# A change to a kernel

A Trainium2 kernel in raw Bass. Each change is traced through the code before it is run; then its result is given, and at the end why.

## The inputs

From the reference program:

~~~python
kernel_name = 'mk_flamingo_gated_d1_seqx_r4_c88f54'
~~~

The reference program's inputs, by name, type and shape:

~~~text
x: float32 [32, 112, 256]
ctx_1024: float32 [32, 375, 256]
g_xattn: float32 [1]
g_ffn: float32 [1]
L0_xattn_Wq: float32 [256, 256]
L0_xattn_bq: float32 [256]
L0_xattn_Wk: float32 [256, 256]
L0_xattn_bk: float32 [256]
L0_xattn_Wv: float32 [256, 256]
L0_xattn_bv: float32 [256]
L0_xattn_Wo: float32 [256, 256]
L0_xattn_bo: float32 [256]
L0_xattn_w1: float32 [64, 3]
L0_xattn_b1: float32 [64]
L0_xattn_w2: float32 [64, 64]
L0_xattn_b2: float32 [64]
L0_xattn_w3: float32 [1, 64]
L0_xattn_b3: float32 [1]
L0_ffn_w_gate: float32 [1024, 256]
L0_ffn_w_up: float32 [1024, 256]
L0_ffn_w_down: float32 [256, 1024]
~~~

## The kernel

This version passes the check below. Parts that the changes do not touch are left out, as marked.

~~~python
import math
from contextlib import ExitStack
import concourse.bass as bass
from concourse import mybir
F32 = mybir.dt.float32
BF16 = mybir.dt.bfloat16
ALU = mybir.AluOpType
ACT = mybir.ActivationFunctionType
AX = mybir.AxisListType
B, SQ, SK, D = 32, 112, 375, 256
H, DK = 16, 16
P = 128
C = D // P
HG = P // DK
KC = 3
KR = SK // KC
VW = 32
F = 1024
FC = F // P
DH = 64
LOG_T_MIN, LOG_T_MAX = math.log(0.1), math.log(10.0)
EPS = 1e-5
ROUND = 1.5 * 2.0 ** 23
FLT_MAX = 3.4028234663852886e38
PARTS = 3
K_STACK = [0, 1, 2, 0, 1, 0]
STACK = len(K_STACK) * DK
MROW = STACK
# ... lines 29 to 35 stand in the diff
    with es:
        def sb(name, shape, dt=F32):
            return es.enter_context(nc.sbuf_tensor(name, shape, dt))
        def ps(name, shape, dt=F32):
            return es.enter_context(nc.psum_tensor(name, shape, dt))
        def sem(name):
            return es.enter_context(nc.semaphore(name))
        wq, wk, wv, wo = (sb(f"w{n}_sb", [P, C, D]) for n in "qkvo")
        bq, bk = sb("bq_sb", [P, C]), sb("bk_sb", [P, C])
        bv, bo = sb("bv_sb", [P, D]), sb("bo_sb", [P, D])
        w1b = sb("w1b_sb", [P, 3, DH])
        w2t, w3b = sb("w2t_sb", [DH, DH]), sb("w3b_sb", [DH, P])
        b1, b2, b3 = sb("b1_sb", [DH, 1]), sb("b2_sb", [DH, 1]), sb("b3_sb", [P, 1])
        gx, tg = sb("gx_sb", [P, 1]), sb("tg_sb", [P, 1])
        ident, identb = sb("ident_sb", [P, P]), sb("identb_sb", [P, P], BF16)
        hmask = sb("hmask_sb", [P, HG])
# ... lines 52 to 58 stand in the diff
        kst = [sb(f"kst{i}", [MROW + PARTS, H, SK], BF16) for i in range(RING)]
        qst = [sb(f"qst{i}", [MROW + PARTS, H, SQ], BF16) for i in range(RING)]
        va = [sb(f"va{i}", [KR, KC, H, VW]) for i in range(RING)]
        sumk, sumq = sb("sumk", [P, RING, C]), sb("sumq", [P, RING, C])
        nm = sb("nm", [SQ, RING, H])
        nmp, nmr, nmt = sb("nmp", [SQ, PARTS, H], BF16), sb("nmr", [SQ, H]), sb("nmt", [PARTS * H, SQ], BF16)
        ex = sb("ex", [SQ, 4, SK])
        stats = sb("stats", [SQ, RING, H, 6])
# ... lines 67 to 85 stand in the diff
        s_kmm, s_kp0, s_kr1, s_kp1, s_kp2 = (sem(f"s_k_{i}") for i in ("projected", "part0", "rest1", "part1", "part2"))
        s_qmm, s_qp0, s_qr1, s_qp1, s_qp2 = (sem(f"s_q_{i}") for i in ("projected", "part0", "rest1", "part1", "part2"))
        s_vmm, s_vc = sem("s_v_projected"), sem("s_v_copied")
        s_kst = [sem(f"s_kstack{i}") for i in range(RING)]
        s_qst = [sem(f"s_qstack{i}") for i in range(RING)]
        s_qd = sem("s_q_in_dram")
        s_s, s_max, s_e1, s_bn = sem("s_scores"), sem("s_max"), sem("s_exp1"), sem("s_bn")
        s_mp, s_mpx, s_mt, s_mtc, s_mrow = sem("s_m_split"), sem("s_m_chain"), sem("s_m_transposed"), sem("s_m_copied"), sem("s_m_rows")
        s_feat, s_fx = sem("s_feats"), sem("s_feat_chain")
        s_h1, s_g1, s_h2, s_g2, s_h3, s_lt, s_ltx, s_c = (sem(f"s_mlp_{i}") for i in ("h1", "g1", "h2", "g2", "h3", "logt", "clip", "c"))
        s_st, s_e2, s_pv, s_oc = sem("s_scores_t"), sem("s_exp2"), sem("s_pv"), sem("s_o_copied")
        s_ob, s_rl, s_on, s_onx, s_ong = (sem(f"s_o_{i}") for i in ("back", "recip", "normed", "guard_chain", "guarded"))
        s_ott, s_otc, s_op, s_xb, s_x2 = sem("s_ot"), sem("s_ot_copied"), sem("s_o_projected"), sem("s_xb"), sem("s_x2")
        WEIGHTS = 15
        TGBO = 3
        def count(per_batch, n_s, j, extra=0):
            return per_batch * n_s + extra + (RING * per_batch) * j
        def ring_count(per_use, n_s, j, ring=RING):
            return per_use * (n_s // ring + 1) + (RING // ring * per_use) * j
        def pair_count(n_s, j):
# ... lines 106 to 132 stand in the diff
            at = names.index(piece)
            while n >= -1:
                at -= 1
                if at < 0:
                    n, at = n - 1, len(names) - 1
                if n >= -1 and active(names[at], n):
                    return emptied(names[at], n, j)
            return None
        def timeline(engine, slot):
            for t in range(-SLOTS, SLOTS * LOOP_FROM):
                slot(t, 0)
# ... lines 144 to 150 stand in the diff
        def _(sp):
            sp.dma_start(res[:, :, :], x_d.rearrange("b s d -> s b d")).then_inc(s_x, 16)
            for i in range(2):
                sp.dma_start(ctxt[:, i], ctx_d[i].rearrange("(c p) k -> p c k", p=P)).then_inc(s_ctx[i], 16)
            for dst, name in ((wq, "wqt"), (wk, "wkt"), (wv, "wvt"), (wo, "wot")):
                sp.dma_start(dst[:, :, :], cst[name].rearrange("(c p) o -> p c o", p=P)).then_inc(s_w, 16)
            for dst, name in ((bq, "bq"), (bk, "bk"), (bv, "bv"), (bo, "bo"), (w2t, "w2t"), (w3b, "w3b"),
                              (b1, "b1"), (b2, "b2"), (b3, "b3"), (gx, "gx")):
                sp.dma_start(dst[:, :], cst[name]).then_inc(s_w, 16)
            sp.dma_start(w1b[:, :, :], cst["w1b"]).then_inc(s_w, 16)
            sp.dma_start(ident[:, :], cst["ident"]).then_inc(s_k, 16)
            sp.dma_start(hmask[:, :], cst["hmask"]).then_inc(s_k, 16)
            def slot(t, j):
                n, p = divmod(t, SLOTS)
# ... lines 165 to 172 stand in the diff
                    sp.dma_start(qst[b % RING][MROW:MROW + PARTS], nmt[:, :]).then_inc(s_mrow, 16)
                if p == 4 and f < B:
                    if f >= RING:
                        sp.wait_ge(s_st, count(2 * SLOTS, f - RING, j, 2 * SLOTS))
                        sp.sem_inc(s_gate, 1)
                    sp.wait_ge(s_kp2, count(2, f, j, 2))
                    for i, part in enumerate(K_STACK):
                        for c in range(C):
                            dst = kst[f % RING][i * DK:(i + 1) * DK].rearrange("d (h c) k -> d h c k", c=C)[:, :, c, :]
                            sp.dma_start(dst, kp[:, f % 2, c, part, :]).then_inc(s_kst[f % RING], 16)
                    sp.wait_ge(s_qp2, count(1, f, j, 1))
                    sp.dma_start(qbounce[f % RING].rearrange("r (p c) q -> p r (c q)", c=C),
                                 qp[:, f % 2].rearrange("p r c q -> p r (c q)")).then_inc(s_qd, 16)
                    sp.wait_ge(s_qd, count(16, f, j, 16))
                    for row, first in ((0, 0), (3, 1), (5, 2)):
                        src = qbounce[f % RING][first:PARTS].rearrange("r (d h) q -> (r d) (h q)", d=DK)
# ... lines 189 to 192 left out
        def _(pool):
            for i in range(RING):
# ... lines 195 to 197 left out
                pool.wait_ge(s_prp, 2 * i + 2)
            def slot(t, j):
                n, p = divmod(t, SLOTS)
                f, m = n + 1, n - 3
                if p == 0 and 0 <= n - 1 < B:
                    b = n - 1
                    src = nm[:, b % RING, :]
                    pool.wait_ge(s_max, count(SLOTS, b, j, SLOTS))
                    if b > 0:
                        pool.wait_ge(s_mt, count(1, b, j))
                    pool.sem_inc(s_gate, 1)
                    nc.gpsimd.tensor_scalar(nmp[:, 0], src, 1.0, 0.0, ALU.mult, ALU.add).then_inc(s_mpx, 1)
                    pool.wait_ge(s_mpx, count(3, b, j, 1))
                    nc.gpsimd.tensor_tensor(nmr[:, :], src, nmp[:, 0], ALU.subtract).then_inc(s_mpx, 1)
                    pool.wait_ge(s_mpx, count(3, b, j, 2))
                    pool.sem_inc(s_gate, 1)
# ... lines 214 to 221 stand in the diff
                    pool.wait_ge(s_kp1, count(2, f, j, c + 1))
                    nc.gpsimd.tensor_tensor(kp[:, f % 2, c, 2], r1k[:, c], kp[:, f % 2, c, 1], ALU.subtract).then_inc(s_kp2, 1)
                if p == 3 and f < B:
                    pool.wait_ge(s_qr1, count(2, f, j, 2))
                    pool.sem_inc(s_gate, 1)
# ... lines 227 to 233 stand in the diff
                    if m > 0:
                        pool.wait_ge(s_x2, count(1, m, j))
                    nc.gpsimd.tensor_tensor(xb[:, :], res[:, m + RING * j, :], tgbo[0:SQ, :], ALU.add).then_inc(s_xb, 1)
                    pool.wait_ge(s_on, count(1, m, j, 1))
                    pool.sem_inc(s_gate, 1)
                    nc.gpsimd.tensor_scalar(onn[:, :], on[:, :], 0.0, -FLT_MAX, ALU.min, ALU.max).then_inc(s_onx, 1)
                    nc.gpsimd.tensor_scalar(on[:, :], on[:, :], FLT_MAX, 0.0, ALU.min, ALU.max).then_inc(s_onx, 1)
                    if m > 0:
                        pool.wait_ge(s_ott, count(1, m, j))
                    pool.wait_ge(s_onx, count(2, m, j, 2))
                    nc.gpsimd.tensor_tensor(ong[:, :], onn[:, :], on[:, :], ALU.add).then_inc(s_ong, 1)
            timeline(pool, slot)
        @block.vector
        def _(dve):
            steps = [0]
            def chain(ins):
# ... lines 250 to 257 left out
            chain(nc.vector.tensor_scalar(tgbo[:, :], bo[:, :], tg[:, 0:1], None, ALU.mult))
            assert steps[0] == TGBO
            chain(nc.vector.tensor_copy(identb[:, :], ident[:, :]))
            for i, s in enumerate((1.0 / (SQ * SK), -1.0 / SQ, 1.0 / (SQ * (SK - 1.0) * (SK // 2) ** 2))):
                chain(nc.vector.tensor_scalar(w1b[:, i], w1b[:, i], s, None, ALU.mult))
            dve.wait_ge(s_x, 16)
            for b in range(B):
                last = nc.vector.bn_stats(st1[:, b], res[:, b, :])
            chain(last)
            for b in range(B):
                last = nc.vector.bn_aggr(mv[:, b], st1[:, b])
            chain(last)
            chain(nc.vector.tensor_scalar(vpe[:, :], mv[:, :, 1], EPS, None, ALU.add))
            dve.wait_ge(s_pra, 2)
            chain(nc.vector.reciprocal(rstd[:, :], sdev[:, :]))
# ... lines 273 to 333 stand in the diff
                        dve.wait_ge(s_qp2, count(1, f, j))
# ... lines 335 to 348 stand in the diff
                    dve.wait_ge(s_rl, count(1, m, j, 1))
                    if m > 0:
# ... lines 351 to 374 stand in the diff
            act.wait_ge(s_w, 16 * WEIGHTS)
            nc.scalar.activation(tg[:, :], gx[:, :], ACT.Tanh).then_inc(s_pra, 1)
            act.wait_ge(s_pre, 10)
# ... lines 378 to 385 stand in the diff
                    nc.scalar.activation(hid2[:, :], p_m[0:DH, 0:2 * H], ACT.Gelu, bias=b2[:, 0:1]).then_inc(s_g2, 1)
                if 0 <= t - 1 < SLOTS * B:
                    ne, pe_ = divmod(t - 1, SLOTS)
                    act.wait_ge(s_max, count(SLOTS, ne, j, pe_ + 1))
                    if t - 1 >= 2:
                        act.wait_ge(s_bn, count(SLOTS, ne, j, pe_ - 1))
                    for i in range(2):
                        h = 2 * pe_ + i
# ... lines 394 to 433 stand in the diff
                    nc.scalar.activation(kp[:, f % 2, c, 0], p_m[:, 0:SK], ACT.Identity, bias=bk[:, c:c + 1],
                                         accum_out=sumk[:, f % RING, c:c + 1]).then_inc(s_kp0, 1)
                if p == 3 and f < B:
                    act.wait_ge(s_qmm, count(1, f, j, 1))
                    if f >= 2:
                        act.wait_ge(s_qd, count(16, f - 2, j, 16))
# ... lines 440 to 455 stand in the diff
            pe.wait_ge(s_pre, 11)
            def take(piece, n, j):
                free = before(piece, n, j)
                if free is not None:
# ... lines 460 to 477 stand in the diff
                    mm(p_m[0:DH, 0:2 * H], w2t[:, :], hid1[:, :], start=True, stop=True).then_inc(s_h2, 1)
                if 0 <= t < SLOTS * B:
                    if p == 0:
                        pe.wait_ge(s_kst[n % RING], ring_count(192, n, j))
                        pe.wait_ge(s_qst[n % RING], ring_count(48, n, j))
                    if t >= 2:
                        pe.wait_ge(s_e1, count(SLOTS, n, j, p - 1))
                    for i in range(2):
# ... lines 486 to 491 stand in the diff
                    if pr == 0:
                        pe.wait_ge(s_mrow, count(16, nr, j, 16))
                        if nr == 0:
                            pe.wait_ge(s_prp, 2 * RING)
                    for i in range(2):
                        h = 2 * pr + i
# ... lines 498 to 506 stand in the diff
                    pe.wait_ge(s_e2, count(2 * SLOTS, ng, j, 4 * grp + 4))
                    if grp == 0:
                        pe.wait_ge(s_vc, count(2, ng, j, 2))
                        if ng > 0:
                            pe.wait_ge(s_oc, count(1, ng, j))
                    for c in range(KC):
                        for i in range(4):
# ... lines 514 to 575 stand in the diff
    with es:
        def sb(name, shape, dt=F32):
            return es.enter_context(nc.sbuf_tensor(name, shape, dt))
        def ps(name, shape, dt=F32):
            return es.enter_context(nc.psum_tensor(name, shape, dt))
        def sem(name):
            return es.enter_context(nc.semaphore(name))
        WC = D * F // P
# ... lines 584 to 587 left out
        ones, identb, ident = sb("ones", [P, P]), sb("identb2", [P, P], BF16), sb("ident2", [P, P])
        gf, tgf, tgd = sb("gf_sb", [P, 1]), sb("tgf", [P, 1]), sb("tgd", [P, 1])
        mv, rstd, vpe, sdev = sb("mv2", [SQ, B, 2]), sb("rstd2", [SQ, B]), sb("vpe2", [SQ, B]), sb("sdev2", [SQ, B])
        xn = [sb(f"fxn{i}", [SQ, D]) for i in range(2)]
# ... lines 592 to 605 left out
        s_w, s_pre, s_pra, s_prp, s_tot = (sem(f"s_f_{i}") for i in ("weights", "setup_dve", "setup_act", "setup_pool", "wtotals"))
        s_xn, s_sx, s_xr, s_xc, s_xq, s_xt, s_xtc = (sem(f"s_f_{i}") for i in ("xn", "xscale", "xround", "xclip", "xquant", "xt", "xt_copied"))
# ... lines 608 to 610 left out
        s_gate = sem("s_f_gate")
# ... lines 612 to 749 left out
def gated_block(nc, x_d, ctx_d, cst, out_d):
    qbounce = nc.dram_tensor("qbounce", (RING, PARTS, DK * H, SQ), BF16).ap()
    with nc.sbuf_tensor("res", [SQ, B, D], F32) as res, nc.sbuf_tensor("st2", [SQ, B, 6], F32) as st2:
        attention(nc, cst, x_d, ctx_d, qbounce, res, st2)
        ffn(nc, cst, res, st2, out_d)
def kernel(x, ctx_1024, g_xattn, g_ffn, L0_xattn_Wq, L0_xattn_bq, L0_xattn_Wk, L0_xattn_bk, L0_xattn_Wv, L0_xattn_bv,
# ... lines 756 to 766 left out
    arrays = {
# ... lines 768 to 777 left out
        "ident": np.eye(P, dtype=np.float32), "hmask": np.tile(np.eye(HG, dtype=np.float32), (DK, 1)),
# ... lines 779 to 785 left out
~~~

## The check

Each version is built for the chip and then run in the instruction-level simulator with its race detector on. The run must end, and the outputs must be finite and agree with the reference within bounds. A version can fail by a data race, a semaphore race, a deadlock, NaN or inf, wrong values, a read of memory that it has not written, or a refusal by the build. The simulator fills memory that was never written with NaN and refuses most reads of bytes that still belong to an earlier tile.

## Change 1, to the kernel above

~~~diff
--- before.py
+++ after.py
@@ -29,7 +29,7 @@
 SLOTS = 8
 RING = 4
 BACK = 20
-LOOP_FROM = 4
+LOOP_FROM = 6
 TURNS = (B - 2 - LOOP_FROM) // RING
 def attention(nc, cst, x_d, ctx_d, qbounce, res, st2):
     es = ExitStack()
@@ -52,7 +52,7 @@
         tgbo = sb("tgbo", [P, D])
         st1, mv = sb("st1", [SQ, B, 6]), sb("mv", [SQ, B, 2])
         rstd, vpe, sdev = sb("rstd", [SQ, B]), sb("vpe", [SQ, B]), sb("sdev", [SQ, B])
-        ctxt = sb("ctxt", [P, 2, C, SK])
+        ctxt = sb("ctxt", [P, RING, C, SK])
         xn, xnt = sb("xn", [SQ, D]), sb("xnt", [P, C, SQ])
         kp, qp = sb("kp", [P, 2, C, PARTS, SK], BF16), sb("qp", [P, 2, PARTS, C, SQ], BF16)
         r1k, r1q = sb("r1k", [P, C, SK]), sb("r1q", [P, C, SQ])
@@ -67,19 +67,20 @@
         fa, fb, fc, fd = (sb(f"f{i}", [SQ, 2 * H]) for i in "abcd")
         prod, prodm = sb("prod", [P, 2, C]), sb("prodm", [P, 2, HG, C])
         hid1, hid2 = sb("hid1", [DH, 2 * H]), sb("hid2", [DH, 2 * H])
-        lt, lt2 = sb("lt", [P, 2 * H]), sb("lt2", [P, 2 * H])
+        lt, lt1, lt2 = (sb(x, [P, 2 * H]) for x in ("lt", "lt1", "lt2"))
         ct = sb("ct", [P, RING, H])
         pt = sb("pt", [KR, 8, KC, SQ])
         oa = sb("oa", [P, H // 4, SQ])
         rl, on, onn, ong = sb("rl", [SQ, H]), sb("on", [SQ, D]), sb("onn", [SQ, D]), sb("ong", [SQ, D])
         ot, xb = sb("ot", [P, C, SQ]), sb("xb", [SQ, D])
         p_s = [ps(f"p_s{i}", [P, 2, 512]) for i in range(2)]
-        p_t = [ps(f"p_t{i}", [P, KC, SQ]) for i in range(2)]
+        p_t = [ps(f"p_t{i}", [P, 512]) for i in range(2)]
+        RIDE, RIDE_M = KC * SQ, (KC + 1) * SQ
         p_o = ps("p_o", [P, H // 4, SQ])
         p_m = ps("p_m", [P, 512])
         s_gate = sem("s_gate")
         s_w, s_x, s_k = sem("s_weights"), sem("s_x_loaded"), sem("s_consts")
-        s_ctx = [sem("s_ctx0"), sem("s_ctx1")]
+        s_ctx = [sem(f"s_ctx{i}") for i in range(RING)]
         s_pre = sem("s_setup_dve")
         s_prp, s_pra = sem("s_setup_pool"), sem("s_setup_act")
         s_xn, s_xt, s_xtc = sem("s_xn"), sem("s_xt"), sem("s_xt_copied")
@@ -106,27 +107,31 @@
             return n_s // 2 + 2 * j
         def held(engine, value):
             return value if isinstance(value, int) else engine.snap(value)
-        ORDER = [(0, "MT"), (0, "XT"), (1, "K0"), (2, "H1"), (2, "K1"), (3, "H2"), (3, "Q"), (3, "H3"), (4, "V0"),
-                 (5, "OB"), (5, "V1"), (6, "OT"), (7, "OP")]
+        ORDER = [(0, "K0"), (1, "K1"), (2, "OP"), (3, "H2"), (3, "Q"), (4, "V0"), (5, "V1"), (6, "OB")]
+        RIDERS = {0: ["OT"], 1: ["XT", "MT"], 2: ["H1"], 3: ["H3"]}
         def active(piece, n):
-            if piece in ("XT", "K0", "K1", "Q", "V0", "V1"):
+            if piece in ("V0", "V1"):
+                return 0 <= n < B
+            if piece in ("XT", "K0", "K1", "Q"):
                 return 0 <= n + 1 < B
             if piece == "MT":
                 return 0 <= n - 1 < B
             if piece in ("H1", "H2", "H3"):
                 return n % 2 == 0 and 2 <= n <= B
+            if piece in ("OT", "OP"):
+                return 0 <= n - 4 < B
             return 0 <= n - 3 < B
         def emptied(piece, n, j):
-            f, m = n + 1, n - 3
+            f, m, m4 = n + 1, n - 3, n - 4
             return {
                 "MT": lambda: (s_mtc, count(1, n, j)), "XT": lambda: (s_xtc, count(1, f, j, 1)),
                 "K0": lambda: (s_kr1, count(2, f, j, 1)), "K1": lambda: (s_kr1, count(2, f, j, 2)),
                 "Q": lambda: (s_qr1, count(2, f, j, 2)),
-                "V0": lambda: (s_vc, count(2, f, j, 1)), "V1": lambda: (s_vc, count(2, f, j, 2)),
+                "V0": lambda: (s_vc, count(2, n, j, 1)), "V1": lambda: (s_vc, count(2, n, j, 2)),
                 "H1": lambda: (s_g1, pair_count(n, j)), "H2": lambda: (s_g2, pair_count(n, j)),
                 "H3": lambda: (s_lt, pair_count(n, j)),
-                "OB": lambda: (s_on, count(1, m, j, 1)), "OT": lambda: (s_otc, count(1, m, j, 1)),
-                "OP": lambda: (s_x2, count(1, m, j, 1)),
+                "OB": lambda: (s_on, count(1, m, j, 1)), "OT": lambda: (s_otc, count(1, m4, j, 1)),
+                "OP": lambda: (s_x2, count(1, m4, j, 1)),
             }[piece]()
         def before(piece, n, j):
             names = [q for _, q in ORDER]
@@ -144,7 +149,7 @@
             with engine.Fori(0, TURNS) as j:
                 for u in range(SLOTS * RING):
                     slot(SLOTS * LOOP_FROM + u, j)
-            for t in range(SLOTS * (LOOP_FROM + RING * TURNS), SLOTS * (B + 3)):
+            for t in range(SLOTS * (LOOP_FROM + RING * TURNS), SLOTS * (B + 4)):
                 slot(t, 0)
         block = es.enter_context(nc.Block())
         @block.sync
@@ -165,8 +170,9 @@
                 f = n + 1
                 if p == 0 and n >= 0 and n + 2 < B:
                     src = ctx_d[held(sp, n + 2 + RING * j)]
-                    sp.wait_ge(s_vmm, count(2, n, j, 2))
-                    sp.dma_start(ctxt[:, n % 2], src.rearrange("(c p) k -> p c k", p=P)).then_inc(s_ctx[n % 2], 16)
+                    if n >= 2:
+                        sp.wait_ge(s_vmm, count(2, n - 2, j, 2))
+                    sp.dma_start(ctxt[:, (n + 2) % RING], src.rearrange("(c p) k -> p c k", p=P)).then_inc(s_ctx[(n + 2) % RING], 16)
                 if p == 1 and 0 <= n - 1 < B:
                     b = n - 1
                     sp.wait_ge(s_mtc, count(1, b, j, 1))
@@ -214,8 +220,8 @@
                     nc.gpsimd.tensor_scalar(nmp[:, 1], nmr[:, :], 1.0, 0.0, ALU.mult, ALU.add).then_inc(s_mpx, 1)
                     pool.wait_ge(s_mpx, count(3, b, j, 3))
                     nc.gpsimd.tensor_tensor(nmp[:, 2], nmr[:, :], nmp[:, 1], ALU.subtract).then_inc(s_mp, 1)
-                if p in (1, 2) and f < B:
-                    c = p - 1
+                if p in (0, 1) and f < B:
+                    c = p
                     pool.wait_ge(s_kr1, count(2, f, j, c + 1))
                     pool.sem_inc(s_gate, 1)
                     nc.gpsimd.tensor_scalar(kp[:, f % 2, c, 1], r1k[:, c], 1.0, 0.0, ALU.mult, ALU.add).then_inc(s_kp1, 1)
@@ -227,7 +233,7 @@
                     nc.gpsimd.tensor_scalar(qp[:, f % 2, 1], r1q[:, :, :], 1.0, 0.0, ALU.mult, ALU.add).then_inc(s_qp1, 1)
                     pool.wait_ge(s_qp1, count(1, f, j, 1))
                     nc.gpsimd.tensor_tensor(qp[:, f % 2, 0], r1q[:, :, :], qp[:, f % 2, 1], ALU.subtract).then_inc(s_qp2, 1)
-                if p == 5 and 0 <= m < B:
+                if p == 6 and 0 <= m < B:
                     if m == 0:
                         pool.wait_ge(s_x, 16)
                         pool.wait_ge(s_pre, TGBO)
@@ -273,61 +279,71 @@
             odd, even = float(SK // 2), float(SK - SK // 2)
             def slot(t, j):
                 n, p = divmod(t, SLOTS)
-                f, m = n + 1, n - 3
+                f, m, m4 = n + 1, n - 3, n - 4
                 if p == 0 and f < B:
                     if f > 0:
                         dve.wait_ge(s_xt, count(1, f, j))
                     nc.vector.tensor_scalar(xn[:, :], res[:, f + RING * j, :], mv[:, f + RING * j, 0:1], rstd[:, bass.ds(f + RING * j, 1)],
                                             ALU.subtract, ALU.mult).then_inc(s_xn, 1)
-                if 0 <= t < SLOTS * B:
-                    dve.wait_ge(s_s, count(SLOTS, n, j, p + 1))
-                    nc.vector.tensor_reduce(nm[:, n % RING, 2 * p:2 * p + 2], p_s[t % 2][0:SQ, :, 0:SK], axis=AX.X, op=ALU.max,
-                                            negate=True).then_inc(s_max, 1)
-                if p in (1, 2) and f < B:
-                    c = p - 1
-                    dve.wait_ge(s_kp0, count(2, f, j, c + 1))
-                    if f > 0:
-                        dve.wait_ge(s_kp2, count(2, f - 1, j, c + 1))
-                    nc.vector.scalar_tensor_tensor(out=r1k[:, c], in0=p_m[:, 0:SK], scalar=bk[:, c:c + 1], in1=kp[:, f % 2, c, 0],
-                                                   op0=ALU.add, op1=ALU.subtract).then_inc(s_kr1, 1)
+                if p == 4 and n % 2 == 0 and 2 <= n <= B:
+                    dve.wait_ge(s_lt, pair_count(n, j))
+                    nc.vector.tensor_scalar(lt1[:, :], lt[:, :], LOG_T_MIN, LOG_T_MAX, ALU.max, ALU.min).then_inc(s_ltx, 1)
+                    dve.wait_ge(s_ltx, 3 * (n // 2) - 1 + 6 * j)
+                    if n > 2:
+                        dve.wait_ge(s_c, pair_count(n, j) - 1)
+                    nc.vector.tensor_scalar(lt2[:, :], lt1[:, :], -math.log(2.0), None, ALU.add).then_inc(s_ltx, 1)
                 if 0 <= t - 2 < SLOTS * B:
                     nb, pb = divmod(t - 2, SLOTS)
                     dve.wait_ge(s_e1, count(SLOTS, nb, j, pb + 1))
                     for i in range(2):
                         last = nc.vector.bn_stats(stats[:, nb % RING, 2 * pb + i], ex[:, 2 * (t % 2) + i, :])
                     last.then_inc(s_bn, 1)
+                if 0 <= t < SLOTS * B:
+                    dve.wait_ge(s_s, count(SLOTS, n, j, p + 1))
+                    nc.vector.tensor_reduce(nm[:, n % RING, 2 * p:2 * p + 2], p_s[t % 2][0:SQ, :, 0:SK], axis=AX.X, op=ALU.max,
+                                            negate=True).then_inc(s_max, 1)
+                if p in (0, 1) and f < B:
+                    c = p
+                    dve.wait_ge(s_kp0, count(2, f, j, c + 1))
+                    if f > 0:
+                        dve.wait_ge(s_kp2, count(2, f - 1, j, c + 1))
+                    nc.vector.scalar_tensor_tensor(out=r1k[:, c], in0=p_m[:, 0:SK], scalar=bk[:, c:c + 1], in1=kp[:, f % 2, c, 0],
+                                                   op0=ALU.add, op1=ALU.subtract).then_inc(s_kr1, 1)
                 if p == 1 and n % 2 == 0 and 2 <= n <= B:
-                    u = pair_count(n, j)
                     r0 = (n - 2) % RING
                     sv = stats[:, r0:r0 + 2].rearrange("q b h s -> q (b h) s")
                     me, ve, mo, vo = sv[:, :, 1], sv[:, :, 2], sv[:, :, 4], sv[:, :, 5]
-                    k = [0]
-                    def then(ins):
-                        k[0] += 1
-                        ins.then_inc(s_fx, 1)
                     def upto(i):
                         dve.wait_ge(s_fx, 7 * (n // 2 - 1) + i + (7 * 2) * j)
                     dve.wait_ge(s_bn, count(SLOTS, n, j))
                     if n > 2:
                         dve.wait_ge(s_h1, pair_count(n, j) - 1)
-                    then(nc.vector.scalar_tensor_tensor(out=fa[:, :], in0=me, scalar=even / odd, in1=mo, op0=ALU.mult, op1=ALU.add))
-                    then(nc.vector.tensor_tensor(fb[:, :], me, mo, ALU.subtract))
-                    then(nc.vector.tensor_tensor(fc[:, :], ve, vo, ALU.add))
+                    nc.vector.scalar_tensor_tensor(out=fa[:, :], in0=me, scalar=even / odd, in1=mo, op0=ALU.mult, op1=ALU.add).then_inc(s_fx, 1)
+                    nc.vector.tensor_tensor(fb[:, :], me, mo, ALU.subtract).then_inc(s_fx, 1)
+                    nc.vector.tensor_tensor(fc[:, :], ve, vo, ALU.add).then_inc(s_fx, 1)
                     nc.vector.tensor_tensor(prod[:, :, :], sumq[:, r0:r0 + 2, :], sumk[:, r0:r0 + 2, :], ALU.mult).then_inc(s_fx, 1)
-                    k[0] += 1
                     upto(1)
-                    then(nc.vector.reciprocal(fa[:, :], fa[:, :]))
+                    nc.vector.reciprocal(fa[:, :], fa[:, :]).then_inc(s_fx, 1)
                     upto(2)
-                    then(nc.vector.scalar_tensor_tensor(out=fb[:, :], in0=fb[:, :], scalar=even * odd / SK, in1=fb[:, :], op0=ALU.mult, op1=ALU.mult))
+                    nc.vector.scalar_tensor_tensor(out=fb[:, :], in0=fb[:, :], scalar=even * odd / SK, in1=fb[:, :], op0=ALU.mult, op1=ALU.mult).then_inc(s_fx, 1)
                     upto(4)
                     nc.vector.tensor_tensor(prodm[:, :, :, :], prod[:, :, :].unsqueeze(2).to_broadcast([P, 2, HG, C]),
                                             hmask[:, :].unsqueeze(1).unsqueeze(3).to_broadcast([P, 2, HG, C]), ALU.mult)
                     upto(6)
-                    then(nc.vector.tensor_tensor(fc[:, :], fc[:, :], fb[:, :], ALU.add))
+                    nc.vector.tensor_tensor(fc[:, :], fc[:, :], fb[:, :], ALU.add).then_inc(s_fx, 1)
+                    upto(5)
+                    nc.vector.tensor_tensor(fd[:, :], fa[:, :], fa[:, :], ALU.mult).then_inc(s_ltx, 1)
                     upto(7)
-                    nc.vector.tensor_tensor(fd[:, :], fa[:, :], fa[:, :], ALU.mult).then_inc(s_ltx, 1)
-                    dve.wait_ge(s_ltx, 2 * (n // 2 - 1) + 1 + 4 * j)
+                    dve.wait_ge(s_ltx, 3 * (n // 2) - 2 + 6 * j)
                     nc.vector.tensor_tensor(fd[:, :], fd[:, :], fc[:, :], ALU.mult).then_inc(s_feat, 1)
+                if p == 2 and 0 <= m4 < B:
+                    dve.wait_ge(s_op, count(1, m4, j, 1))
+                    dve.wait_ge(s_xb, count(1, m4, j, 1))
+                    nc.vector.scalar_tensor_tensor(out=res[:, m4 + RING * j, :], in0=p_m[0:SQ, 0:D], scalar=tg[0:SQ, 0:1], in1=xb[:, :],
+                                                   op0=ALU.mult, op1=ALU.add).then_inc(s_x2, 1)
+                if p == 3 and 0 <= m4 < B:
+                    dve.wait_ge(s_x2, count(1, m4, j, 1))
+                    nc.vector.bn_stats(st2[:, m4 + RING * j, :], res[:, m4 + RING * j, :])
                 if p == 3 and f < B:
                     dve.wait_ge(s_qp0, count(2, f, j, 2))
                     if f > 0:
@@ -335,14 +351,18 @@
                     for c in range(C):
                         nc.vector.scalar_tensor_tensor(out=r1q[:, c], in0=p_m[:, c * SQ:(c + 1) * SQ], scalar=bq[:, c:c + 1], in1=qp[:, f % 2, 2, c],
                                                        op0=ALU.add, op1=ALU.subtract).then_inc(s_qr1, 1)
-                if p == 3 and n % 2 == 0 and 2 <= n <= B:
-                    dve.wait_ge(s_h3, pair_count(n, j))
-                    nc.vector.tensor_scalar(lt[:, :], p_m[:, 0:2 * H], b3[:, 0:1], LOG_T_MIN, ALU.add, ALU.max).then_inc(s_lt, 1)
-                    dve.wait_ge(s_lt, pair_count(n, j))
-                    if n > 2:
-                        dve.wait_ge(s_c, pair_count(n, j) - 1)
-                    nc.vector.tensor_scalar(lt2[:, :], lt[:, :], LOG_T_MAX, -math.log(2.0), ALU.min, ALU.add).then_inc(s_ltx, 1)
-                if p == 5 and 0 <= m < B:
+                if p in (4, 5) and 0 <= n < B:
+                    if p == 4 and n == 0:
+                        dve.wait_ge(s_prp, 2 * RING)
+                    if p == 4 and n >= RING:
+                        dve.wait_ge(s_pv, count(4, n - RING, j, 4))
+                    dve.wait_ge(s_vmm, count(2, n, j, p - 3))
+                    for ch in ((0, 1) if p == 4 else (2,)):
+                        last = nc.vector.tensor_tensor(va[n % RING][:, ch, :, 0:DK],
+                                                       p_m[0:KR, (ch % 2) * D:(ch % 2 + 1) * D].rearrange("k (h d) -> k h d", d=DK),
+                                                       bv[0:KR, :].rearrange("k (h d) -> k h d", d=DK), ALU.add)
+                    last.then_inc(s_vc, 1)
+                if p == 6 and 0 <= m < B:
                     ob = p_m[0:SQ, 0:H * VW].rearrange("q (h v) -> q h v", v=VW)
                     dve.wait_ge(s_ob, count(1, m, j, 1))
                     nc.vector.reciprocal(rl[:, :], ob[:, :, DK]).then_inc(s_rl, 1)
@@ -351,24 +371,6 @@
                         dve.wait_ge(s_ong, count(1, m, j))
                     nc.vector.tensor_tensor(on[:, :].rearrange("q (h d) -> q h d", d=DK), ob[:, :, 0:DK],
                                             rl[:, :].unsqueeze(2).to_broadcast([SQ, H, DK]), ALU.mult).then_inc(s_on, 1)
-                if p in (4, 5) and f < B:
-                    if p == 4 and f == 0:
-                        dve.wait_ge(s_prp, 2 * RING)
-                    if p == 4 and f >= RING:
-                        dve.wait_ge(s_pv, count(4, f - RING, j, 4))
-                    dve.wait_ge(s_vmm, count(2, f, j, p - 3))
-                    for ch in ((0, 1) if p == 4 else (2,)):
-                        last = nc.vector.tensor_tensor(va[f % RING][:, ch, :, 0:DK],
-                                                       p_m[0:KR, (ch % 2) * D:(ch % 2 + 1) * D].rearrange("k (h d) -> k h d", d=DK),
-                                                       bv[0:KR, :].rearrange("k (h d) -> k h d", d=DK), ALU.add)
-                    last.then_inc(s_vc, 1)
-                if p == 7 and 0 <= m < B:
-                    dve.wait_ge(s_op, count(1, m, j, 1))
-                    dve.wait_ge(s_xb, count(1, m, j, 1))
-                    nc.vector.scalar_tensor_tensor(out=res[:, m + RING * j, :], in0=p_m[0:SQ, 0:D], scalar=tg[0:SQ, 0:1], in1=xb[:, :],
-                                                   op0=ALU.mult, op1=ALU.add).then_inc(s_x2, 1)
-                    dve.wait_ge(s_x2, count(1, m, j, 1))
-                    nc.vector.bn_stats(st2[:, m + RING * j, :], res[:, m + RING * j, :])
             timeline(dve, slot)
         @block.scalar
         def _(act):
@@ -378,8 +380,29 @@
             nc.scalar.activation(sdev[:, :], vpe[:, :], ACT.Sqrt).then_inc(s_pra, 1)
             def slot(t, j):
                 n, p = divmod(t, SLOTS)
-                f, m = n + 1, n - 3
-                if p == 3 and n % 2 == 0 and 2 <= n <= B:
+                f, m, m4 = n + 1, n - 3, n - 4
+                pair = n % 2 == 0 and 2 <= n <= B
+                if p == 1 and 0 <= m4 < B:
+                    act.wait_ge(s_ott, count(1, m4, j, 1))
+                    if m4 > 0:
+                        act.wait_ge(s_op, count(1, m4, j))
+                    for c in range(C):
+                        last = nc.scalar.copy(ot[:, c, :], p_t[c][:, RIDE:RIDE + SQ])
+                    last.then_inc(s_otc, 1)
+                if p == 2 and 0 <= n - 1 < B:
+                    b = n - 1
+                    act.wait_ge(s_mt, count(1, b, j, 1))
+                    if b > 0:
+                        act.wait_ge(s_mrow, count(16, b, j))
+                    nc.scalar.copy(nmt[:, :], p_t[0].ap().bitcast(BF16)[0:PARTS * H, 2 * RIDE_M:2 * RIDE_M + SQ]).then_inc(s_mtc, 1)
+                if p == 2 and f < B:
+                    act.wait_ge(s_xt, count(1, f, j, 1))
+                    if f > 0:
+                        act.wait_ge(s_qmm, count(1, f, j))
+                    for c in range(C):
+                        last = nc.scalar.copy(xnt[:, c, :], p_t[c][:, RIDE:RIDE + SQ])
+                    last.then_inc(s_xtc, 1)
+                if p == 3 and pair:
                     act.wait_ge(s_h2, pair_count(n, j))
                     if n > 2:
                         act.wait_ge(s_h3, pair_count(n, j) - 1)
@@ -394,40 +417,32 @@
                         last = nc.scalar.activation(ex[:, 2 * ((t - 1) % 2) + i, :], p_s[(t - 1) % 2][0:SQ, i, 0:SK], ACT.Exp,
                                                     bias=nm[:, ne % RING, h:h + 1])
                     last.then_inc(s_e1, 1)
-                if p == 4 and n % 2 == 0 and 2 <= n <= B:
-                    act.wait_ge(s_ltx, 2 * (n // 2) + 4 * j)
-                    r0 = (n - 2) % RING
-                    nc.scalar.activation(ct[:, r0:r0 + 2].rearrange("p b h -> p (b h)"), lt2[:, :], ACT.Exp, scale=-1.0).then_inc(s_c, 1)
-                r = t - BACK
+                r = t - BACK - 1
                 if 0 <= r < SLOTS * B:
                     nr, pr = divmod(r, SLOTS)
-                    if pr == 0 and nr % 2 == 0:
-                        act.wait_ge(s_c, nr // 2 + 1 + 2 * j)
                     if r % 2 == 0 and r >= 4:
                         act.wait_ge(s_pv, count(4, nr, j, pr // 2 - 1))
                     for i in range(2):
                         h = 2 * pr + i
                         act.wait_ge(s_st, count(2 * SLOTS, nr, j, h + 1))
-                        nc.scalar.activation(pt[:, (2 * r + i) % 8], p_t[i][0:KR, :, :], ACT.Exp,
+                        if h == 0 and nr % 2 == 0:
+                            act.wait_ge(s_c, nr // 2 + 1 + 2 * j)
+                        nc.scalar.activation(pt[:, (2 * r + i) % 8], p_t[i][0:KR, 0:RIDE].rearrange("k (c q) -> k c q", c=KC), ACT.Exp,
                                              scale=ct[0:KR, nr % RING, h:h + 1]).then_inc(s_e2, 1)
-                if p == 0 and 0 <= n - 1 < B:
-                    b = n - 1
-                    act.wait_ge(s_mt, count(1, b, j, 1))
-                    if b > 0:
-                        act.wait_ge(s_mrow, count(16, b, j))
-                    nc.scalar.copy(nmt[:, :], p_m.ap().bitcast(BF16)[0:PARTS * H, 0:SQ]).then_inc(s_mtc, 1)
-                if p == 0 and f < B:
-                    act.wait_ge(s_xt, count(1, f, j, 1))
-                    if f > 0:
-                        act.wait_ge(s_qmm, count(1, f, j))
-                    nc.scalar.copy(xnt[:, :, :], p_m[:, 0:C * SQ].rearrange("p (c q) -> p c q", c=C)).then_inc(s_xtc, 1)
-                if p == 2 and n % 2 == 0 and 2 <= n <= B:
+                if p == 2 and pair:
                     act.wait_ge(s_h1, pair_count(n, j))
                     if n > 2:
                         act.wait_ge(s_h2, pair_count(n, j) - 1)
-                    nc.scalar.activation(hid1[:, :], p_m[0:DH, 0:2 * H], ACT.Gelu, bias=b1[:, 0:1]).then_inc(s_g1, 1)
-                if p in (1, 2) and f < B:
-                    c = p - 1
+                    nc.scalar.activation(hid1[:, :], p_t[0][0:DH, RIDE:RIDE + 2 * H], ACT.Gelu, bias=b1[:, 0:1]).then_inc(s_g1, 1)
+                if p == 3 and pair:
+                    act.wait_ge(s_h3, pair_count(n, j))
+                    nc.scalar.activation(lt[:, :], p_t[0][:, RIDE:RIDE + 2 * H], ACT.Identity, bias=b3[:, 0:1]).then_inc(s_lt, 1)
+                if p == 4 and pair:
+                    act.wait_ge(s_ltx, 3 * (n // 2) + 6 * j)
+                    r0 = (n - 2) % RING
+                    nc.scalar.activation(ct[:, r0:r0 + 2].rearrange("p b h -> p (b h)"), lt2[:, :], ACT.Exp, scale=-1.0).then_inc(s_c, 1)
+                if p in (0, 1) and f < B:
+                    c = p
                     act.wait_ge(s_kmm, count(2, f, j, c + 1))
                     if f >= 2 and c == 0:
                         act.wait_ge(s_kst[(f - 2) % RING], ring_count(192, f - 2, j))
@@ -440,16 +455,11 @@
                     for c in range(C):
                         nc.scalar.activation(qp[:, f % 2, 2, c], p_m[:, c * SQ:(c + 1) * SQ], ACT.Identity, bias=bq[:, c:c + 1],
                                              accum_out=sumq[:, f % RING, c:c + 1]).then_inc(s_qp0, 1)
-                if p == 4 and 0 <= m < B:
+                if p == 5 and 0 <= m < B:
                     act.wait_ge(s_pv, count(4, m, j, 4))
                     if m > 0:
                         act.wait_ge(s_ob, count(1, m, j))
                     nc.scalar.copy(oa[:, :, :], p_o[:, :, :]).then_inc(s_oc, 1)
-                if p == 6 and 0 <= m < B:
-                    act.wait_ge(s_ott, count(1, m, j, 1))
-                    if m > 0:
-                        act.wait_ge(s_op, count(1, m, j))
-                    nc.scalar.copy(ot[:, :, :], p_m[:, 0:C * SQ].rearrange("p (c q) -> p c q", c=C)).then_inc(s_otc, 1)
             timeline(act, slot)
         @block.tensor
         def _(pe):
@@ -460,18 +470,9 @@
                     pe.wait_ge(*free)
             def slot(t, j):
                 n, p = divmod(t, SLOTS)
-                f, m = n + 1, n - 3
+                f, m, m4 = n + 1, n - 3, n - 4
                 mm = nc.tensor.matmul
-                def mlp(piece):
-                    return active(piece, n)
-                if p == 2 and mlp("H1"):
-                    take("H1", n, j)
-                    pe.wait_ge(s_feat, pair_count(n, j))
-                    r0 = (n - 2) % RING
-                    mm(p_m[0:DH, 0:2 * H], w1b[:, 0], prodm[:, :, :, :].rearrange("p b h c -> p (b h c)"), start=True, stop=False)
-                    mm(p_m[0:DH, 0:2 * H], w1b[0:SQ, 1], nm[:, r0:r0 + 2].rearrange("q b h -> q (b h)"), start=False, stop=False)
-                    mm(p_m[0:DH, 0:2 * H], w1b[0:SQ, 2], fd[:, :], start=False, stop=True).then_inc(s_h1, 1)
-                if p == 3 and mlp("H2"):
+                if p == 3 and active("H2", n):
                     take("H2", n, j)
                     pe.wait_ge(s_g1, pair_count(n, j))
                     pe.sem_inc(s_gate, 1)
@@ -486,6 +487,43 @@
                         h = 2 * p + i
                         last = mm(p_s[t % 2][0:SQ, i, 0:SK], qst[n % RING][0:STACK, h, :], kst[n % RING][0:STACK, h, :], start=True, stop=True)
                     last.then_inc(s_s, 1)
+                if p in (0, 1) and f < B:
+                    c = p
+                    take(f"K{c}", n, j)
+                    if c == 0:
+                        pe.wait_ge(s_ctx[f % RING], ring_count(16, f, j))
+                    for k in range(C):
+                        last = mm(p_m[:, 0:SK], wk[:, k, c * P:(c + 1) * P], ctxt[:, f % RING, k, :], start=(k == 0), stop=(k == C - 1))
+                    last.then_inc(s_kmm, 1)
+                if p == 2 and active("OP", n):
+                    take("OP", n, j)
+                    pe.wait_ge(s_otc, count(1, m4, j, 1))
+                    for k in range(C):
+                        last = mm(p_m[0:SQ, 0:D], ot[:, k, :], wo[:, k, :], start=(k == 0), stop=(k == C - 1))
+                    last.then_inc(s_op, 1)
+                if p == 3 and f < B:
+                    take("Q", n, j)
+                    pe.wait_ge(s_xtc, count(1, f, j, 1))
+                    for c in range(C):
+                        for k in range(C):
+                            last = mm(p_m[:, c * SQ:(c + 1) * SQ], wq[:, k, c * P:(c + 1) * P], xnt[:, k, :], start=(k == 0), stop=(k == C - 1))
+                    last.then_inc(s_qmm, 1)
+                if p in (4, 5) and 0 <= n < B:
+                    take(f"V{p - 4}", n, j)
+                    for ch in ((0, 1) if p == 4 else (2,)):
+                        for k in range(C):
+                            last = mm(p_m[0:KR, (ch % 2) * D:(ch % 2 + 1) * D], ctxt[:, n % RING, k, ch * KR:(ch + 1) * KR], wv[:, k, :],
+                                      start=(k == 0), stop=(k == C - 1))
+                    last.then_inc(s_vmm, 1)
+                if p == 6 and active("OB", n):
+                    take("OB", n, j)
+                    pe.wait_ge(s_oc, count(1, m, j, 1))
+                    for g4 in range(H // 4):
+                        last = nc.tensor.transpose(p_m[0:SQ, g4 * P:(g4 + 1) * P], oa[:, g4, :], ident[:, :])
+                    last.then_inc(s_ob, 1)
+                for piece in RIDERS.get(p - 1, []):
+                    if active(piece, n):
+                        pe.wait_ge(*emptied(piece, n, j))
                 r = t - BACK
                 if 0 <= r < SLOTS * B:
                     nr, pr = divmod(r, SLOTS)
@@ -498,9 +536,36 @@
                         if r > 0:
                             pe.wait_ge(s_e2, count(2 * SLOTS, nr, j, h - 1))
                         for c in range(KC):
-                            last = mm(p_t[i][0:KR, c, :], kst[nr % RING][:, h, c * KR:(c + 1) * KR], qst[nr % RING][:, h, :], start=True, stop=True)
+                            last = mm(p_t[i][0:KR, c * SQ:(c + 1) * SQ], kst[nr % RING][:, h, c * KR:(c + 1) * KR], qst[nr % RING][:, h, :], start=True, stop=True)
                         last.then_inc(s_st, 1)
-                g = r - 1
+                if SLOTS * B <= r < SLOTS * B + SLOTS and p < 4:
+                    pe.wait_ge(s_e2, 2 * SLOTS * B)
+                if p == 0 and active("OT", n):
+                    pe.wait_ge(s_ong, count(1, m4, j, 1))
+                    for c in range(C):
+                        last = nc.tensor.transpose(p_t[c][:, RIDE:RIDE + SQ], ong[:, c * P:(c + 1) * P], ident[0:SQ, 0:SQ])
+                    last.then_inc(s_ott, 1)
+                if p == 1 and active("XT", n):
+                    pe.wait_ge(s_xn, count(1, f, j, 1))
+                    for c in range(C):
+                        last = nc.tensor.transpose(p_t[c][:, RIDE:RIDE + SQ], xn[:, c * P:(c + 1) * P], ident[0:SQ, 0:SQ])
+                    last.then_inc(s_xt, 1)
+                if p == 1 and active("MT", n):
+                    pe.wait_ge(s_mp, count(1, n - 1, j, 1))
+                    pe.sem_inc(s_gate, 1)
+                    nc.tensor.transpose(p_t[0].ap().bitcast(BF16)[0:PARTS * H, 2 * RIDE_M:2 * RIDE_M + SQ], nmp[:, :, :].rearrange("q r h -> q (r h)"),
+                                        identb[0:SQ, 0:SQ]).then_inc(s_mt, 1)
+                if p == 2 and active("H1", n):
+                    pe.wait_ge(s_feat, pair_count(n, j))
+                    r0 = (n - 2) % RING
+                    hp = p_t[0][0:DH, RIDE:RIDE + 2 * H]
+                    mm(hp, w1b[:, 0], prodm[:, :, :, :].rearrange("p b h c -> p (b h c)"), start=True, stop=False)
+                    mm(hp, w1b[0:SQ, 1], nm[:, r0:r0 + 2].rearrange("q b h -> q (b h)"), start=False, stop=False)
+                    mm(hp, w1b[0:SQ, 2], fd[:, :], start=False, stop=True).then_inc(s_h1, 1)
+                if p == 3 and active("H3", n):
+                    pe.wait_ge(s_g2, pair_count(n, j))
+                    mm(p_t[0][:, RIDE:RIDE + 2 * H], w3b[:, :], hid2[:, :], start=True, stop=True).then_inc(s_h3, 1)
+                g = r - 2
                 if 0 <= g < SLOTS * B and g % 2 == 1:
                     ng, pg = divmod(g, SLOTS)
                     grp = pg // 2
@@ -514,62 +579,6 @@
                             last = mm(p_o[VW * i:VW * (i + 1), grp, :], va[ng % RING][:, c, 4 * grp + i, :], pt[:, (2 * (g - 1) + i) % 8, c, :],
                                       start=(c == 0), stop=(c == KC - 1))
                     last.then_inc(s_pv, 1)
-                if p == 0 and active("MT", n):
-                    take("MT", n, j)
-                    pe.wait_ge(s_mp, count(1, n - 1, j, 1))
-                    pe.sem_inc(s_gate, 1)
-                    nc.tensor.transpose(p_m.ap().bitcast(BF16)[0:PARTS * H, 0:SQ], nmp[:, :, :].rearrange("q r h -> q (r h)"),
-                                        identb[0:SQ, 0:SQ]).then_inc(s_mt, 1)
-                if p == 0 and active("XT", n):
-                    take("XT", n, j)
-                    pe.wait_ge(s_xn, count(1, f, j, 1))
-                    for c in range(C):
-                        last = nc.tensor.transpose(p_m[:, c * SQ:(c + 1) * SQ], xn[:, c * P:(c + 1) * P], ident[0:SQ, 0:SQ])
-                    last.then_inc(s_xt, 1)
-                if p in (1, 2) and f < B:
-                    c = p - 1
-                    take(f"K{c}", n, j)
-                    if c == 0:
-                        pe.wait_ge(s_ctx[f % 2], ring_count(16, f, j, 2))
-                    for k in range(C):
-                        last = mm(p_m[:, 0:SK], wk[:, k, c * P:(c + 1) * P], ctxt[:, f % 2, k, :], start=(k == 0), stop=(k == C - 1))
-                    last.then_inc(s_kmm, 1)
-                if p == 3 and f < B:
-                    take("Q", n, j)
-                    pe.wait_ge(s_xtc, count(1, f, j, 1))
-                    for c in range(C):
-                        for k in range(C):
-                            last = mm(p_m[:, c * SQ:(c + 1) * SQ], wq[:, k, c * P:(c + 1) * P], xnt[:, k, :], start=(k == 0), stop=(k == C - 1))
-                    last.then_inc(s_qmm, 1)
-                if p == 3 and mlp("H3"):
-                    take("H3", n, j)
-                    pe.wait_ge(s_g2, pair_count(n, j))
-                    mm(p_m[:, 0:2 * H], w3b[:, :], hid2[:, :], start=True, stop=True).then_inc(s_h3, 1)
-                if p == 5 and active("OB", n):
-                    take("OB", n, j)
-                    pe.wait_ge(s_oc, count(1, m, j, 1))
-                    for g4 in range(H // 4):
-                        last = nc.tensor.transpose(p_m[0:SQ, g4 * P:(g4 + 1) * P], oa[:, g4, :], ident[:, :])
-                    last.then_inc(s_ob, 1)
-                if p in (4, 5) and f < B:
-                    take(f"V{p - 4}", n, j)
-                    for ch in ((0, 1) if p == 4 else (2,)):
-                        for k in range(C):
-                            last = mm(p_m[0:KR, (ch % 2) * D:(ch % 2 + 1) * D], ctxt[:, f % 2, k, ch * KR:(ch + 1) * KR], wv[:, k, :],
-                                      start=(k == 0), stop=(k == C - 1))
-                    last.then_inc(s_vmm, 1)
-                if p == 6 and active("OT", n):
-                    take("OT", n, j)
-                    pe.wait_ge(s_ong, count(1, m, j, 1))
-                    for c in range(C):
-                        last = nc.tensor.transpose(p_m[:, c * SQ:(c + 1) * SQ], ong[:, c * P:(c + 1) * P], ident[0:SQ, 0:SQ])
-                    last.then_inc(s_ott, 1)
-                if p == 7 and active("OP", n):
-                    take("OP", n, j)
-                    pe.wait_ge(s_otc, count(1, m, j, 1))
-                    for k in range(C):
-                        last = mm(p_m[0:SQ, 0:D], ot[:, k, :], wo[:, k, :], start=(k == 0), stop=(k == C - 1))
-                    last.then_inc(s_op, 1)
             timeline(pe, slot)
 def ffn(nc, cst, res, st2, out_d):
     es = ExitStack()
~~~

### Trace

1. Diff by hunk.
- `LOOP_FROM` goes 4→6; `ctxt` goes to RING slots with RING `s_ctx` semaphores; `lt1` is new.
- `p_t` becomes `[P, 512]`, with riders at column 336 and MT at 448.
- `ORDER` keeps only p_m users; `RIDERS`, `active` and `emptied` follow, and V moves to batch n, OT/OP to n-4. The timeline ends at B+4.
- SP changes its ctx reload wait. Pool moves K parts to p 0,1 and the output guard to p 6.
- DVE is reordered; the `s_ltx` count is now 3 per pair; va uses n; the residual moves to p 2/3.
- ACT copies the riders from p_t, writes `lt`, and exps r = t-21.
- PE reorders, adds rider waits and a tail wait on `s_e2`; PV uses g = r-2.

2. Space. ctxt grows by 2·2·375·4 = 6000 bytes. The big terms are kst 48000, res 32768, va 24576, qst 14336, ctxt 12000, pt 10752, kp 9000 and weights 8192; everything together is near 193000 bytes, below 208 KiB by well over 5 KiB. PSUM is 4 banks for p_s, 2 for p_t, 1 for p_o (1792 bytes) and 1 for p_m: eight. MT ends at fp32 column 448+56 = 504, inside the bank.

3. Loop bounds. TURNS = (32-2-6)//4 = 6, so the loop covers n = 6..9 plus 4j, up to 29. `n + 2 < B` gives 31 < 32 and m4 starts at 2, so every guard that is fixed at trace time holds for all turns. The tail runs n = 30..35. Modulo 4, 2 and 8 indices repeat every 32 slots.

4. ctxt. At n=0 SP loads ctx 2 into slot 2 and at n=1 ctx 3 into slot 3, both fresh. At n=2 it loads ctx 4 into slot 0 after `s_vmm >= count(2, 0, j, 2)` = 2, when V of batch 0 is done; K0/K1 of batch 0 precede V on PE. PE waits `ring_count(16, f, j)`: f=0 gives 16, f=4 gives 32, with one increment per four batches. V reads `n % RING`, already waited for one batch earlier by K0. Each semaphore has a single load in flight.

5. Do PE riders collide with ACT's exp reads of p_t? The Trainium skill's PSUM page makes any two engines on one bank and quadrant an error. At slot t PE writes head 2pr+1 after `s_e2 >= 16nr + 2pr`, so every earlier exp has finished. The new scores are exped by ACT in slot t+1, because r is now t-BACK-1.
- OT at p 0: ACT at p 1 begins with `act.wait_ge(s_ott, ...)`, before its exps.
- XT, MT at p 1: ACT at p 2 begins with waits on `s_mt` and `s_xt`; XT precedes MT on PE, so the nmt copy also follows both.
- H1 at p 2 and H3 at p 3: ACT waits `s_h1`, `s_h3` after that slot's exps and before the next slot's.
No exp overlaps a rider write.

6. The opposite direction: PE overwriting while ACT reads a rider. `for piece in RIDERS.get(p - 1, [])` waits `s_otc` at p 1, `s_xtc`/`s_mtc` at p 2, `s_g1` at p 3 and `s_lt` at p 4, before scores. At n=-1 only XT is active, and `s_xtc` 1 is waited. First scores r=0 fall at (2,4), after H3 was emptied. In the tail r=256 is (34,4); OT of batch 31 at (35,0) has no score wait, but `pe.wait_ge(s_e2, 2 * SLOTS * B)` = 512 covers it.

7. has_written. Each rider group begins with a start or a transpose after the scores are complete, and none interleaves with an open group in p_t. Data in other columns survives, since only bits are cleared. MT is bf16, 112 elements, even and aligned.

8. p_m chain. Order K0, K1, OP, H2, Q, V0, V1, OB matches PE's issue order, H2 preceding Q in p 3. n=0 K0: before it Q of n=-1, `s_qr1` 2. n=4: OP takes after K1 (`s_kr1`). n=35: OP takes after OB of n=34, `s_on` 32. Each value is the last reader's increment.

9. `s_ltx`. Pair n=2: fd makes 1, waited as 3·1-2 = 1; lt1 makes 2, waited as 2; lt2 makes 3, ACT waits 3. Per turn two pairs give 6j. `fd` moved ahead of `upto(7)`: it reads fa, and `upto(5)` covers the reciprocal. s_fx still gets fa, fb, fc, prod, reciprocal, fb, fc = 7. ACT rewrites `lt` only after its own p 4 wait on the previous `s_ltx`; DVE rewrites lt2 after `s_c`. Is lt written before it is read? `s_lt` comes from ACT's Identity, so yes.

10. Cycles? At p 3: ACT Gelu2 waits H2; PE's H3 waits `s_g2`; ACT's lt waits `s_h3`, then Q's copy runs. PE Q was issued before H3, so ACT's later `s_qmm` wait is met. DVE r1q comes next, and V0 at p 4 waits for it. At p 4 DVE lt1 waits `s_lt`, and ACT's ct waits `s_ltx`. At p 5 the exp h=0 waits `s_c`, already issued. PE head 2 waits `s_e2` 1 only. p 1 feats need bn of (n-1,7), issued earlier in the same DVE slot. At p 0 PE's OT needs `s_ong` from Pool at (n-1,6), which needs DVE `s_on` and PE OB of that slot. Nothing closes a ring.

11. PV. g=8m+7 is issued at (m+3,5); head 15 is exped at (m+3,4). ACT's oa copy is last in p 5, OB at p 6. Group 0 of the next batch at p 7 waits `s_oc`. pt reuse: r=4 waits `s_pv` 1, groups of r=0,1. va of n≥4 waits `s_pv` 4(n-4)+4, done at (n-1,5). DVE waits `s_prp` at n=0 for the pads.

12. Residual. Pool xb of m at (m+3,6) waits `s_x2 >= m`, produced at (m+3,2). DVE writes res at (m+4,2), bn_stats waits `s_x2` at p 3; the last is n=35, inside the range. sumk and sumq rewrites follow ACT's `s_ltx` wait of the earlier pair. SP's s_mrow DMA waits `s_mtc`, now from ACT p 2, and PE first uses its rows at (nr+2,4).

13. Weighing. No fault follows from the printed lines. The riskiest access is the rider write into p_t beside ACT's exp reads, closed by `r = t - BACK - 1` with ACT's rider waits before the exps of the new scores and by the tail wait on 512. The forecast is a pass, with residual doubt over such a wide reordering.

Verdict before the run: it passes the check (chance of passing: 85 in 100).

### Result

The version passed the check.

## Why change 1 passed

A near version deadlocked:

~~~text
DeadlockException: Deadlock detected!
simulate(): machine quiescent with 41 timeline(s) still parked — deadlock:
  core 0 I-1307: parked on SemWait { wait: SyncWait { sync_type: semaphore, id: 154, ant_name: Some("s_pv"), wait_mode: sem_ge_imm, wait_value: Some(4), wait_reg: None }, receive_overhead_ns: 11 }
  core 0 I-184: parked on SemWait { wait: SyncWait { sync_type: semaphore, id: 122, ant_name: Some("s_v_projected"), wait_mode: sem_ge_imm, wait_value: Some(10), wait_reg: None }, receive_overhead_ns: 0 }
[cut]
~~~

From that version to this one:

~~~diff
--- before.py
+++ after.py
@@ -53,5 +53,5 @@
         st1, mv = sb("st1", [SQ, B, 6]), sb("mv", [SQ, B, 2])
         rstd, vpe, sdev = sb("rstd", [SQ, B]), sb("vpe", [SQ, B]), sb("sdev", [SQ, B])
-        ctxt = sb("ctxt", [P, 2, C, SK])
+        ctxt = sb("ctxt", [P, RING, C, SK])
         xn, xnt = sb("xn", [SQ, D]), sb("xnt", [P, C, SQ])
         kp, qp = sb("kp", [P, 2, C, PARTS, SK], BF16), sb("qp", [P, 2, PARTS, C, SQ], BF16)
@@ -81,5 +81,5 @@
         s_gate = sem("s_gate")
         s_w, s_x, s_k = sem("s_weights"), sem("s_x_loaded"), sem("s_consts")
-        s_ctx = [sem("s_ctx0"), sem("s_ctx1")]
+        s_ctx = [sem(f"s_ctx{i}") for i in range(RING)]
         s_pre = sem("s_setup_dve")
         s_prp, s_pra = sem("s_setup_pool"), sem("s_setup_act")
@@ -111,5 +111,7 @@
         RIDERS = {0: ["OT"], 1: ["XT", "MT"], 2: ["H1"], 3: ["H3"]}
         def active(piece, n):
-            if piece in ("XT", "K0", "K1", "Q", "V0", "V1"):
+            if piece in ("V0", "V1"):
+                return 0 <= n < B
+            if piece in ("XT", "K0", "K1", "Q"):
                 return 0 <= n + 1 < B
             if piece == "MT":
@@ -126,5 +128,5 @@
                 "K0": lambda: (s_kr1, count(2, f, j, 1)), "K1": lambda: (s_kr1, count(2, f, j, 2)),
                 "Q": lambda: (s_qr1, count(2, f, j, 2)),
-                "V0": lambda: (s_vc, count(2, f, j, 1)), "V1": lambda: (s_vc, count(2, f, j, 2)),
+                "V0": lambda: (s_vc, count(2, n, j, 1)), "V1": lambda: (s_vc, count(2, n, j, 2)),
                 "H1": lambda: (s_g1, pair_count(n, j)), "H2": lambda: (s_g2, pair_count(n, j)),
                 "H3": lambda: (s_lt, pair_count(n, j)),
@@ -169,6 +171,7 @@
                 if p == 0 and n >= 0 and n + 2 < B:
                     src = ctx_d[held(sp, n + 2 + RING * j)]
-                    sp.wait_ge(s_vmm, count(2, n, j, 2))
-                    sp.dma_start(ctxt[:, n % 2], src.rearrange("(c p) k -> p c k", p=P)).then_inc(s_ctx[n % 2], 16)
+                    if n >= 2:
+                        sp.wait_ge(s_vmm, count(2, n - 2, j, 2))
+                    sp.dma_start(ctxt[:, (n + 2) % RING], src.rearrange("(c p) k -> p c k", p=P)).then_inc(s_ctx[(n + 2) % RING], 16)
                 if p == 1 and 0 <= n - 1 < B:
                     b = n - 1
@@ -349,12 +352,12 @@
                         nc.vector.scalar_tensor_tensor(out=r1q[:, c], in0=p_m[:, c * SQ:(c + 1) * SQ], scalar=bq[:, c:c + 1], in1=qp[:, f % 2, 2, c],
                                                        op0=ALU.add, op1=ALU.subtract).then_inc(s_qr1, 1)
-                if p in (4, 5) and f < B:
-                    if p == 4 and f == 0:
+                if p in (4, 5) and 0 <= n < B:
+                    if p == 4 and n == 0:
                         dve.wait_ge(s_prp, 2 * RING)
-                    if p == 4 and f >= RING:
-                        dve.wait_ge(s_pv, count(4, f - RING, j, 4))
-                    dve.wait_ge(s_vmm, count(2, f, j, p - 3))
+                    if p == 4 and n >= RING:
+                        dve.wait_ge(s_pv, count(4, n - RING, j, 4))
+                    dve.wait_ge(s_vmm, count(2, n, j, p - 3))
                     for ch in ((0, 1) if p == 4 else (2,)):
-                        last = nc.vector.tensor_tensor(va[f % RING][:, ch, :, 0:DK],
+                        last = nc.vector.tensor_tensor(va[n % RING][:, ch, :, 0:DK],
                                                        p_m[0:KR, (ch % 2) * D:(ch % 2 + 1) * D].rearrange("k (h d) -> k h d", d=DK),
                                                        bv[0:KR, :].rearrange("k (h d) -> k h d", d=DK), ALU.add)
@@ -489,7 +492,7 @@
                     take(f"K{c}", n, j)
                     if c == 0:
-                        pe.wait_ge(s_ctx[f % 2], ring_count(16, f, j, 2))
+                        pe.wait_ge(s_ctx[f % RING], ring_count(16, f, j))
                     for k in range(C):
-                        last = mm(p_m[:, 0:SK], wk[:, k, c * P:(c + 1) * P], ctxt[:, f % 2, k, :], start=(k == 0), stop=(k == C - 1))
+                        last = mm(p_m[:, 0:SK], wk[:, k, c * P:(c + 1) * P], ctxt[:, f % RING, k, :], start=(k == 0), stop=(k == C - 1))
                     last.then_inc(s_kmm, 1)
                 if p == 2 and active("OP", n):
@@ -506,9 +509,9 @@
                             last = mm(p_m[:, c * SQ:(c + 1) * SQ], wq[:, k, c * P:(c + 1) * P], xnt[:, k, :], start=(k == 0), stop=(k == C - 1))
                     last.then_inc(s_qmm, 1)
-                if p in (4, 5) and f < B:
+                if p in (4, 5) and 0 <= n < B:
                     take(f"V{p - 4}", n, j)
                     for ch in ((0, 1) if p == 4 else (2,)):
                         for k in range(C):
-                            last = mm(p_m[0:KR, (ch % 2) * D:(ch % 2 + 1) * D], ctxt[:, f % 2, k, ch * KR:(ch + 1) * KR], wv[:, k, :],
+                            last = mm(p_m[0:KR, (ch % 2) * D:(ch % 2 + 1) * D], ctxt[:, n % RING, k, ch * KR:(ch + 1) * KR], wv[:, k, :],
                                       start=(k == 0), stop=(k == C - 1))
                     last.then_inc(s_vmm, 1)
~~~

The easiest place to break is DVE's reuse of `va`. With `g = r - 2`, PE issues the last PV of batch m at slot (m+3,5), behind the V pieces of that slot. In this version DVE at (n,4) waits `count(4, n - RING, j, 4)`. That PV was issued at (n-1,5), before V0 and V1 of slot n.

The near version projected V for f = n+1. At (3,4) DVE waited `s_pv` 4 for batch 0, whose fourth increment PE issues at (3,5). Before it, PE's `take("V1")` waits `s_vc` 9, which the blocked DVE must give. That is a ring. The message fits: one instruction is parked on `s_pv` 4. Another is parked on `s_v_projected` 10, SP's wait at n=4, which V1 of batch 4 never supplied.

Moving V to batch n makes `ctxt` live longer, so it gets RING slots. The load of batch n+2 then replaces batch n-2, guarded by `s_vmm` at `count(2, n - 2, j, 2)`.

In the older kernel `g = r - 1` put that PV at (m+3,4), and the PV block preceded the V block on PE. The deciding rule comes from the code: each engine meets its waits in program order.

The trace in hindsight. The forecast was right. Step 11 decided it: it places the last PV of batch m at (m+3,5) and notes that DVE's wait for `va` was "done at (n-1,5)", exactly the distance the near version lacked. Step 4 closes the longer life of `ctxt`. Step 13 ranks the p_t riders as the riskiest access, while the neighbouring failure lay in the `va` wait. The pass settles the doubt over the wide reordering in the simulator; a chip run is not run.

To carry over. When a software pipeline delays a consumer by a slot, recompute for each ring buffer the slot in which the last reader is issued, and check that no earlier-issued piece on that reader's engine waits on the writer being held back.
